# A change to a kernel

A Trainium2 kernel in Tile. Each change is traced through the code before it is run; then its result is given, and at the end why.

## The inputs

From the reference program:

~~~python
kernel_name = 'mk_adj_seq_d2_adj_512_4fa527'
~~~

The reference program's inputs, by name, type and shape:

~~~text
x: float32 [2708, 512]
adj: int32 [2708, 2708]
L0_gnn_Wq: float32 [512, 512]
L0_gnn_bq: float32 [512]
L0_gnn_Wk: float32 [512, 512]
L0_gnn_bk: float32 [512]
L0_gnn_Wv: float32 [512, 512]
L0_gnn_bv: float32 [512]
L0_gnn_Wo: float32 [512, 512]
L0_gnn_bo: float32 [512]
L0_gnn_W1: float32 [2048, 512]
L0_gnn_b1: float32 [2048]
L0_gnn_W2: float32 [512, 2048]
L0_gnn_b2: float32 [512]
L0_gnn_ln1_g: float32 [512]
L0_gnn_ln1_b: float32 [512]
L0_gnn_ln2_g: float32 [512]
L0_gnn_ln2_b: float32 [512]
L1_gnn_Wq: float32 [512, 512]
L1_gnn_bq: float32 [512]
L1_gnn_Wk: float32 [512, 512]
L1_gnn_bk: float32 [512]
L1_gnn_Wv: float32 [512, 512]
L1_gnn_bv: float32 [512]
L1_gnn_Wo: float32 [512, 512]
L1_gnn_bo: float32 [512]
L1_gnn_W1: float32 [2048, 512]
L1_gnn_b1: float32 [2048]
L1_gnn_W2: float32 [512, 2048]
L1_gnn_b2: float32 [512]
L1_gnn_ln1_g: float32 [512]
L1_gnn_ln1_b: float32 [512]
L1_gnn_ln2_g: float32 [512]
L1_gnn_ln2_b: float32 [512]
~~~

## The kernel

This version passes the check below. Parts that the changes do not touch are left out, as marked.

~~~python
from contextlib import ExitStack
import concourse.bass as bass
import concourse.tile as tile
from concourse import mybir
from concourse.masks import make_identity
from concourse._compat import with_exitstack
F32 = mybir.dt.float32
I32 = mybir.dt.int32
U16 = mybir.dt.uint16
BF16 = mybir.dt.bfloat16
AF = mybir.ActivationFunctionType
ALU = mybir.AluOpType
# ... lines 13 to 16 left out
DM = 512
# ... lines 18 to 20 left out
NC = DM // P
NP = NH // 2
NFC = FF // P
# ... lines 24 to 32 left out
CAPS = (22, 14, 13, 12, 12, 11, 11, 10, 10, 9, 9, 9, 9, 8, 8, 8, 7, 7, 7, 6, 5, 3)
SLOTS = 2
# ... lines 35 to 296 left out
        ) as ps_t, tc.tile_pool(name="ps_f", bufs=3, space=PSUM) as ps_f:
# ... lines 298 to 434 left out
def by_edges(ctx: ExitStack, tc: tile.TileContext, x, xT, adj, layers, out, redo):
# ... lines 436 to 439 left out
    NL = len(layers)
    assert len(CAPS) == NT and max(CAPS) < LIST
# ... lines 442 to 451 left out
    wts = ctx.enter_context(tc.tile_pool(name="wts", bufs=1))
    rows = ctx.enter_context(tc.tile_pool(name="rows", bufs=1))
    small = ctx.enter_context(tc.tile_pool(name="small", bufs=4))
    dn = ctx.enter_context(tc.tile_pool(name="dn", bufs=2))
    ps_a = ctx.enter_context(tc.tile_pool(name="ps_a", bufs=1, space=PSUM))
    stage = ctx.enter_context(ExitStack())
    ps_f = ps = ps_s = None
# ... lines 459 to 461 left out
        ps_f = stage.enter_context(tc.tile_pool(name="ps_f", bufs=n, space=PSUM))
# ... lines 463 to 469 left out
    at = None
# ... lines 471 to 485 left out
    flags = const.tile([P, 4 + NL], F32, name="flags")
    nc.vector.memset(flags, 1.0)
    kv_d = [dram.tile([N, 2 * DM], F32, name=f"kv_d{n}") for n in range(NL)]
    q_d = [dram.tile([N, DM], F32, name=f"q_d{n}") for n in range(NL)]
    zT_d = [None] + [dram.tile([NT, P, NC, P], F32, name=f"zT_d{n}") for n in range(1, NL)]
    xb_d = [None] + [dram.tile([N, DM], F32, name=f"xb_d{n}") for n in range(1, NL)]
# ... lines 492 to 495 left out
    def matrix(w, name, tag, by=None):
# ... lines 497 to 505 left out
    def row(w, name, tag=None):
# ... lines 507 to 509 left out
    def given_columns(w, by=nc.sync):
# ... lines 511 to 518 left out
        short = dn.tile([P, DM], F32, tag="row", name="short", bufs=3)
# ... lines 520 to 529 left out
    def row_of(line, name, scale=None):
# ... lines 531 to 554 left out
    def finish(steps):
        for _ in steps:
# ... lines 557 to 567 left out
    def lists_of(pa):
# ... lines 569 to 607 left out
        by = pa.tile([P, LIST], F32, tag="by", name="by", bufs=1)
# ... lines 609 to 723 left out
            at = pa.tile([P, NT], F32, tag="at", name="at", bufs=1)
# ... lines 725 to 786 left out
        def inverted(parts):
# ... lines 788 to 800 left out
            sums = pa.tile([P, 2 * NT], F32, tag="sums", name="sums", bufs=1)
            nc.vector.tensor_copy(sums, to[:, : 2 * NT])
            nc.vector.tensor_tensor(ident_i, sums[:, :NT], sums[:, NT:], ALU.add)
            nc.vector.tensor_scalar(sums[:, :NT], sums[:, :NT], NT, None, ALU.mult)
            nc.vector.tensor_scalar(sums[:, NT:], sums[:, NT:], 1.0 / P, None, ALU.mult)
            nc.vector.tensor_tensor(place_i, sums[:, :NT], sums[:, NT:], ALU.add)
        return lists, counted, (ranked, inverted)
    def first(w, meanwhile):
        xg = []
        def load(by=nc.sync):
# ... lines 811 to 836 left out
        pa = tc.tile_pool(name="pa", bufs=2)
        lists, counted, placing = lists_of(pa.__enter__())
        done, before = 0, None
        for t in range(NT):
# ... lines 841 to 844 left out
            kv = wts.tile([P, 2 * DM], F32, tag=f"w2_{5 + t % 3}", name="kvs")
            k = project(xs, r, wk, "k")
            if t < NT - 1:
                nc.scalar.copy(kv[:r, :DM], k[:r])
            if 0 < t < NT - 1:
                nc.gpsimd.tensor_tensor(kv[:r, :DM], kv[:r, :DM], bk[:r], ALU.add)
# ... lines 851 to 853 left out
            nc.scalar.copy(kv[:r, DM:], v[:r])
            if before:
                nc.scalar.dma_start(**before)
            before = dict(out=kv_d[0][t * P : t * P + r, :], in_=kv[:r])
            if t == 0:
                finish(load())
            while done < min(NT, 1 + LEAD * t):
                lists(done)
                done += 1
                if done == NT:
                    counts = counted()
            if t == 0:
                bk = row_of(short[0], "bk")
                nc.gpsimd.tensor_tensor(kv[:r, :DM], kv[:r, :DM], bk[:r], ALU.add)
# ... lines 868 to 872 left out
        def last_keys():
            nc.vector.tensor_tensor(kv[:r, :DM], k[:r], bk[:r], ALU.add)
            plus_rest(kv[:r, :DM], k, r)
            plus_rest(kv[:r, DM:], v, r)
            nc.scalar.dma_start(**before)
        return bq, wq, parts, placing[1], pa, tokens, last_keys
    def first_queries(bq, wq, parts, inverted, pa, tokens, last_keys, meanwhile):
# ... lines 880 to 896 left out
        for t in range(NT):
# ... lines 898 to 901 left out
            if t == 2:
# ... lines 903 to 905 left out
                at = ctx.enter_context(tc.tile_pool(name="at", bufs=2))
# ... lines 907 to 923 left out
                zTs = [turned_own(g, xr) for g, xr in zip(blocks[0], xrs)]
            if t == OWN + 1:
                for g, zT in zip(blocks[0], zTs):
                    own_query(g, zT, to[g], bq, wq)
                    advance(0.5)
            if t == OWN + 5:
                zTs = [turned_own(order[2], xrs[2])]
            if t == OWN + 6:
                own_query(order[2], zTs[0], to[order[2]], bq, wq)
            meanwhile(t)
        while made:
            written()
        all_made.append(True)
    def list_of(g):
        gather(listed[: size(g), g, :], rec_d, place_i[: size(g), g : g + 1], P * NT)
    def own_rows(g):
        r = size(g)
        xr = dn.tile([P, DM], F32, tag="row", name="xr", bufs=3)
        gather(xr[:r], x, ident_i[:r, g : g + 1])
        return xr
    def turned_own(g, xr):
        zT = dn.tile([P, NC, P], F32, tag="cT", name="zT", bufs=3)
        flip(xr, size(g), zT[:, :, : size(g)])
        return zT
    def own_query(g, zT, to, bq, wq):
        r = size(g)
        q = project(lambda c: zT[:, c, :r], r, wq, "q")
        nc.vector.scalar_tensor_tensor(to[:r], q[:r], DK**-0.5, bq[:r], ALU.mult, ALU.add)
        plus_rest(to[:r], q, r, DK**-0.5)
    def put(table, s, rows, group):
        move = nc.gpsimd.indirect_dma_start(
            out=table[:, :],
            out_offset=bass.IndirectOffsetOnAxis(ap=s, axis=0),
            in_=rows,
            in_offset=None,
            bounds_check=N - 1,
            oob_is_err=False,
        )
        tc.declare_no_dep(move.ins, group=group, reason="no two tokens have one place")
        tc.add_to_no_dep_group(group, move.ins)
        return move
    def checked():
        sc = at.tile([P, LIST, NH], F32, tag="sc", name="checks", bufs=2)
        sc = sc.rearrange("p s h -> p (s h)")
        longer, most, least = sc[:, :NT], sc[:, NT : NT + 1], sc[:, NT + 1 : NT + 3]
        nc.vector.memset(least, 0.0)
        for g in range(NT):
            nc.gpsimd.tensor_copy(longer[:, g : g + 1], minus[:, g, CAPS[g] : CAPS[g] + 1])
        nc.vector.tensor_reduce(most, longer, AX.X, ALU.max)
        nc.vector.tensor_scalar(flags[:, 1:2], most, 0.0, None, ALU.is_lt)
        nc.vector.tensor_reduce(least[:, 0:1], minus[:, : NT - 1, 0], AX.X, ALU.min)
        nc.vector.tensor_copy(least[:LW, 1:2], minus[:LW, NT - 1, 0:1])
        nc.vector.tensor_scalar(flags[:, 2:4], least, 0.0, None, ALU.is_equal)
    def fetch(n, to, table, g):
        r = size(g)
        if n == 0:
            gather(to[:r], table, ident_i[:r, g : g + 1])
        else:
            nc.sync.dma_start(out=to[:r], in_=table[g * P : g * P + r, :])
    def gather(to, table, s, most=N):
        return nc.gpsimd.indirect_dma_start(
            out=to,
            out_offset=None,
            in_=table[:, :],
            in_offset=bass.IndirectOffsetOnAxis(ap=s, axis=0),
            bounds_check=most - 1,
            oob_is_err=False,
        )
    def asked(n, g):
        r = size(g)
        if g in own:
            return own.pop(g)
        if n == 0 and not all_made:
            return None
        q = at.tile([P, DM], F32, tag="q", name="q", bufs=QB)
        fetch(n, q, q_d[n], g)
        return q
    def chunks_of(g):
        S = CAPS[g]
        k = (S + SLOTS - 1) // SLOTS
# ... lines 1004 to 1011 stand in the diff
        def weights(self, kv, s0, c):
            r = self.r
            nc.vector.tensor_tensor(
                kv[:r, :c, :DM],
                kv[:r, :c, :DM],
                self.q[:r].unsqueeze(1).to_broadcast([r, c, DM]),
                ALU.mult,
            )
            nc.vector.tensor_reduce(
                self.sc[:r, s0 : s0 + c, :],
                kv[:r, :c, :DM].rearrange("p s (h d) -> p s h d", d=DK),
                AX.X,
                ALU.add,
            )
        def weigh(self, kv, s0, c):
            r, g, p = self.r, self.g, self.p
            if s0 == 0:
                self.acc = at.tile([P, SLOTS, DM], F32, tag="acc", name="acc", bufs=2)
                self.wide = c
            for s in range(s0, s0 + c):
                nc.scalar.activation(
                    p[:r, s, :], self.sc[:r, s, :], AF.Exp, bias=minus[:r, g, s : s + 1]
                )
            to = self.acc[:r] if s0 == 0 else kv[:r, :, DM:]
            for i in range(1, c):
                for h in range(NH):
                    hd = slice(h * DK, (h + 1) * DK)
                    nc.scalar.activation(
                        to[:, i, hd],
                        kv[:r, i, DM + h * DK : DM + (h + 1) * DK],
                        AF.Copy,
                        scale=p[:r, s0 + i, h : h + 1],
                    )
            nc.vector.tensor_tensor(
                to[:, 0, :].rearrange("p (h d) -> p h d", d=DK),
                kv[:r, 0, DM:].rearrange("p (h d) -> p h d", d=DK),
# ... lines 1048 to 1056 stand in the diff
            while wide > 1:
                h = wide // 2
                nc.vector.tensor_tensor(
                    acc[:r, :h, :], acc[:r, :h, :], acc[:r, wide - h : wide, :], ALU.add
                )
                wide -= h
            nc.vector.tensor_reduce(
                peak[:r, g : g + 1],
                self.sc[:r, :S, :].rearrange("p s h -> p (s h)"),
                AX.X,
                ALU.max,
                apply_absolute_value=True,
            )
            su = small.tile([P, NH], F32, tag="su", name="su")
            nc.vector.tensor_reduce(
                su[:r], self.p[:r, :S, :].rearrange("p s h -> p h s"), AX.X, ALU.add
            )
            nc.vector.reciprocal(su[:r], su[:r])
            self.su = su
        def divided(self):
            r = self.r
            cx = at.tile([P, DM], F32, tag="cx", name="cx", bufs=CXB)
            for h in range(NH):
                hd = slice(h * DK, (h + 1) * DK)
                nc.scalar.activation(
                    cx[:r, hd], self.acc[:r, 0, hd], AF.Copy, scale=self.su[:r, h : h + 1]
                )
            return cx
    places = []
    written = [[] for _ in range(NL)]
    def rows_of_keys(n):
        if n == NL - 1 and not places:
            places.extend([None] * KVB + ["wk", "wv"])
        tag = places[0] if places else None
        if places:
            places.append(places.pop(0))
        if tag is None:
            return at.tile([P, SLOTS, 2 * DM], F32, tag="kv", name="kv", bufs=KVB)
        kv = wts.tile([P, NC, DM], F32, tag=tag, name="kv")
        return kv.rearrange("p c n -> p (c n)").rearrange("p (s n) -> p s n", s=SLOTS)
    def loads(n):
        ready = []
        for g, s0, c in (chunk for g in order for chunk in chunks_of(g)):
            r = size(g)
            kv = rows_of_keys(n)
            for s in range(s0, s0 + c):
                load = gather(kv[:r, s - s0, :], kv_d[n], idx[:r, g, s : s + 1])
                for move in written[n]:
                    tc.add_manual_dep(
                        load.ins,
                        move.ins.name,
                        mybir.DependencyInfo(
                            mybir.DependencyClass.Sync, mybir.DependencyReason.DATA
                        ),
                        reason="every row of keys is in its place",
                    )
                written[n].clear()
            ready.append(kv)
            if len(ready) > EARLY:
                yield ready.pop(0)
        yield from ready
    def norm(z, r, gain, shift, st=None, between=None):
        if st is None:
            st = small.tile([P, 6], F32, tag="st", name="st")
            nc.vector.bn_stats(st[:r], z[:r])
        mv = small.tile([P, 2], F32, tag="mv", name="mv")
        nc.vector.bn_aggr(mv[:r], st[:r])
        va = small.tile([P, 1], F32, tag="va", name="va")
        nc.vector.tensor_scalar(va[:r], mv[:r, 1:2], EPS, None, ALU.add)
        rd = small.tile([P, 1], F32, tag="rd", name="rd")
        nc.gpsimd.tensor_tensor(rd[:r], va[:r], mhalf[:r], ALU.pow)
        nc.vector.scalar_tensor_tensor(
            z[:r], z[:r], mv[:r, 0:1], gain[:r], ALU.subtract, ALU.mult
        )
        if between:
            between()
        nc.vector.scalar_tensor_tensor(z[:r], z[:r], rd[:r], shift[:r], ALU.mult, ALU.add)
    def spread(z):
        st = small.tile([P, 6], F32, tag="st", name="st")
        nc.vector.bn_stats(st, z)
        return st
    def flip(z, r, to, shift=None):
        tp = ps.tile([P, NC, P], F32, tag="g", name="tp")
        for c in range(NC):
            nc.tensor.transpose(tp[:, c, :r], z[:r, c * P : (c + 1) * P], ident[:r, :r])
        if shift is None:
            nc.scalar.copy(to, tp[:, :, :r])
            return
        for c in range(NC):
# ... lines 1146 to 1148 left out
    class Layer:
        def __init__(self, n, w):
            self.n, self.w, self.w1, self.w2, self.due = n, w, [], [], None
            self.apart, self.other = True, False
            self.stores = nc.sync
# ... lines 1154 to 1159 left out
                place = dn.tile([P, DM], F32, tag="row", name="raw", bufs=3)
# ... lines 1161 to 1165 left out
        def load_w1(self, j, by=nc.sync):
# ... lines 1167 to 1171 left out
        def load_w2(self, j, by=nc.sync):
# ... lines 1173 to 1185 left out
        def load_second(self, part, temp):
# ... lines 1187 to 1196 left out
            if self.n == NL - 1:
# ... lines 1198 to 1203 left out
            place = dn.tile([P, DM], F32, tag="row", name="raw", bufs=3)
            self.unsettled += raw_columns(nxt, ("bo",), place)
            self.nbo = self.unsettled[-1][0]
        def preloaded(self, tiles, temp):
            places = []
            for _ in range(2):
                both = at.tile([P, SLOTS, DM], F32, tag="acc", name="zTs", bufs=2)
# ... lines 1211 to 1238 left out
            qs = dn.tile([P, DM], F32, tag="row", name="qs", bufs=3)
# ... lines 1240 to 1254 left out
                xb = dn.tile([P, DM], F32, tag="row", name="xb", bufs=3)
# ... lines 1256 to 1258 left out
        def attended(self, block, got, xbs=None):
            cTs, hs = [], []
            def turn(g):
                r = size(g)
                cx = got.pop(g)
# ... lines 1264 to 1294 left out
        def feed_forward(self, block, hs, hT):
# ... lines 1296 to 1298 left out
            apart = self.n == NL - 1 and block == blocks[-1]
            if apart:
                wide = [
                    at.tile([P, SLOTS, 2 * DM], F32, tag="kv", name="fts", bufs=KVB)
                    for _ in range(2)
                ]
                wide = [t.rearrange("p s (i w) -> p (s i) w", w=2 * P) for t in wide]
# ... lines 1306 to 1335 left out
            for f in range(NFC):
# ... lines 1337 to 1345 left out
                if apart:
                    ft = wide[f // 8][:, f % 8, :]
# ... lines 1348 to 1368 left out
            for g, a, h in zip(block, accs, hs):
# ... lines 1370 to 1385 left out
                if self.n == NL - 1:
# ... lines 1387 to 1389 left out
        def prepared(self):
            place = wts.tile([P, NC, DM], F32, tag="wq", name="forms")
            place = place.rearrange("p c n -> p (c n)")
            W = 2 * P
            self.slots = [place[:, i * W : (i + 1) * W] for i in range(3)]
            sums = place[:, 3 * W : 6 * W].rearrange("p (two s t) -> p two s t", two=2, t=P)
            self.sums = [sums[:, i] for i in range(2)]
# ... lines 1397 to 1399 left out
        def form(self, j):
            w, W = self.w2[j], 2 * P
            b11, b12, b21, b22 = w[:, 0, :W], w[:, 0, W:], w[:, 1, :W], w[:, 1, W:]
            t2, t3, t4 = self.slots if j < NFC // 2 - 2 else self.other_slots
            nc.vector.tensor_tensor(t3, b22, b12, ALU.subtract)
            nc.vector.tensor_tensor(b12, b12, b11, ALU.subtract)
            nc.vector.tensor_tensor(t2, b22, b12, ALU.subtract)
            nc.vector.tensor_tensor(t4, b21, t2, ALU.subtract)
            for i, t in enumerate((t2, t3, t4)):
                nc.sync.dma_start(out=form_d[j, i], in_=t)
        def form_back(self, j):
            W = 2 * P
# ... lines 1412 to 1420 left out
        def feed_forward_by_seven(self, k, block, hs, hT):
            J, W = NFC // 2 - 1, 2 * P
# ... lines 1423 to 1427 left out
            def sums(j):
                f0, f1 = fts[2 * j], fts[2 * j + 1]
                s = self.sums[j % 2]
                nc.vector.tensor_tensor(s[:, 0], f1[:, P:], f0[:, P:], ALU.add)
                nc.vector.tensor_tensor(f0[:, P:], f0[:, :P], f0[:, P:], ALU.subtract)
                nc.vector.tensor_tensor(s[:, 1], s[:, 0], f0[:, :P], ALU.subtract)
                nc.vector.tensor_tensor(s[:, 2], f1[:, :P], s[:, 1], ALU.subtract)
            def products(j):
                f0, f1, w, s = fts[2 * j], fts[2 * j + 1], self.w2[j], self.sums[j % 2]
                t2, t3, t4 = self.slots
                first, last = j == 0, j == J - 1
                for to, left, right, start, stop in (
                    (a1[:, L], f1[:, P:], t4, first, last),
                    (c0[:, R], s[:, 1], t2, first, False),
                    (c1[:, L], f0[:, P:], t3, first, False),
# ... lines 1443 to 1452 left out
            for f in range(NFC):
# ... lines 1454 to 1469 left out
                if f % 2 == 0 and j > 0:
                    sums(j - 1)
# ... lines 1472 to 1475 left out
                f, w = 2 * J + i, self.w2[J]
                nc.tensor.matmul(a0, fts[f][:, :P], w[:, i, :], start=False, stop=False)
            for cols in (L, R):
                for i in range(2):
                    f, w = 2 * J + i, self.w2[J]
                    nc.tensor.matmul(
                        a1[:, cols],
                        fts[f][:, P:],
                        w[:, i, cols],
                        start=False,
                        stop=False,
                    )
            products(J - 1)
            zA, zB = hs
            u2 = dn.tile([P, W], F32, tag="ft", name="u2", bufs=4)
            u34 = dn.tile([P, DM], F32, tag="row", name="u34", bufs=3)
            def twice(t):
                return t.unsqueeze(1).to_broadcast([P, 2, W])
            def pair(t):
                return t.rearrange("p (two n) -> p two n", two=2)
            nc.scalar.copy(u2, c0[:, L])
            nc.vector.tensor_tensor(zA[:, L], u2, zA[:, L], ALU.add)
            nc.vector.tensor_tensor(u2, c0[:, R], u2, ALU.add)
            nc.vector.tensor_tensor(pair(u34), pair(c1), twice(u2), ALU.add)
            nc.vector.tensor_tensor(zB[:, R], c1[:, R], zB[:, R], ALU.add)
            nc.vector.tensor_tensor(zA, a0, zA, ALU.add)
            nc.vector.tensor_tensor(zB, a1, zB, ALU.add)
            nc.vector.tensor_tensor(zA[:, R], u34[:, R], zA[:, R], ALU.add)
            nc.vector.tensor_tensor(pair(zB), pair(zB), twice(u34[:, L]), ALU.add)
            stB = []
            norm(zA, P, self.g2, self.e2, between=lambda: stB.append(spread(zB)))
            norm(zB, P, self.g2, self.e2, stB[0])
            yield list(hs)
        def keys_values(self, block, zs):
            n = self.n + 1
            kvs = at.tile([P, SLOTS, 2 * DM], F32, tag="kv", name="kvs", bufs=KVB)
            zTs = []
            def turn(i):
                g, z = block[i], zs[i]
                r = size(g)
                zT = dn.tile([P, NC, P], F32, tag="cT", name="zT", bufs=3)
                if r < P:
                    nc.gpsimd.memset(zT, 0.0)
                flip(z, r, zT[:, :, :r], self.nbo)
                zTs.append(zT)
            turn(0)
            if block != blocks[-1]:
                turn(1)
            yield
            for i, (g, z) in enumerate(zip(block, zs)):
                r, zT = size(g), zTs[i]
                kv = kvs[:, i, :]
                k = project(lambda c: zT[:, c, :r], r, self.kv[0], "k")
                nc.vector.tensor_tensor(kv[:r, :DM], k[:r], self.bk[:r], ALU.add)
                plus_rest(kv[:r, :DM], k, r)
                if len(zTs) == 1:
                    turn(1)
                v = project(lambda c: zT[:, c, :r], r, self.kv[1], "v")
                nc.scalar.copy(kv[:r, DM:], v[:r])
                plus_rest(kv[:r, DM:], v, r)
                nc.sync.dma_start(out=zT_d[n][g], in_=zT)
                nc.sync.dma_start(out=xb_d[n][g * P : g * P + r, :], in_=z[:r])
                yield
            for i, g in enumerate(block):
                r = size(g)
                written[n].append(
                    put(kv_d[n], ident_i[:r, g : g + 1], kvs[:r, i, :], f"kv{n}")
                )
            yield
    now = Layer(0, layers[0])
    blocks = [(20, 19), (18, 17), (8, 9), (7, 10), (6, 11), (5, 12)]
    blocks += [(4, 13), (3, 14), (2, 15), (1, 16), (NT - 1, 0)]
    NB = len(blocks)
    order = [g for block in blocks for g in block]
    def attend(n, got):
        peak = small.tile([P, NT], F32, tag="peak", name="peak", bufs=1)
        nc.vector.memset(peak, 0.0)
        loaded = loads(n)
        steps = []
        for g in order:
# ... lines 1556 to 1567 stand in the diff
                if i == 0:
                    while q is None:
# ... lines 1570 to 1576 stand in the diff
                if q is None and g != order[-1]:
                    q, later = later or asked(n, order[order.index(g) + 1]), None
                if g == order[-3] and i == 2:
                    later = asked(n, order[-1])
# ... lines 1581 to 1587 stand in the diff
                t2[0].sums(peak)
            if t3 and t3[-1]:
                got[t3[0].g] = t3[0].divided()
            yield c / SLOTS if step else 0.2
        nc.vector.tensor_reduce(flags[:, 4 + n : 5 + n], peak, AX.X, ALU.max)
        nc.vector.tensor_scalar(
            flags[:, 4 + n : 5 + n], flags[:, 4 + n : 5 + n], SAFE, None, ALU.is_le
        )
    def settled():
        held = small.tile([P, 1], F32, tag="held", name="held", bufs=1)
        nc.vector.tensor_reduce(held, flags, AX.X, ALU.min)
        yield
        pr = ps.tile([P, DM], F32, tag="g", name="pr")
        nc.tensor.matmul(pr[:1, :1], ones[:, :1], held, start=True, stop=True)
        nc.vector.tensor_scalar(redo, pr[:1, :1], P - 0.5, None, ALU.is_lt)
        yield
        yield nc.values_load(redo[0:1, 0:1], min_val=0, max_val=1)
    credit = 0.0
    def advance(more):
        nonlocal credit
        if not more:
            return
        credit = min(credit + more, 1.5)
        while credit > 0 and len(got) < CXB:
            cost = next(ahead, None)
            if cost is None:
                break
            credit -= cost
    def until(g):
        while g not in got:
            next(ahead)
    got = {}
    ahead = attend(0, got)
    early = {}
    def beside_keys(t):
        if t == NT - 3:
            now.load_first()
        if t > NT - 3:
            now.load_second(t + 2 - NT, temp)
    def beside_queries(t):
        if t in (8, 10, 12, 14):
            now.load_w1(t // 2 - 4, nc.gpsimd)
            now.load_w2(t // 2 - 4, nc.gpsimd)
        if t == 6:
            now.settle()
        if t == 16:
            now.load_w1(4, nc.scalar)
            now.load_w2(4, nc.scalar)
        if t > OWN + 1:
            advance(0.65)
        if t == NT - 10:
            early[0] = now.residuals(blocks[0])
        if t == NT - 8:
            until(blocks[0][0])
            early[0] = now.attended(blocks[0], got, early[0])
            next(early[0])
        if t == NT - 7:
            until(blocks[0][1])
            next(early[0])
            for _ in blocks[0]:
                next(early[0])
        if t == NT - 2:
            *_, early[0] = early[0]
            early[0] = early[0], now.turned(blocks[0], early[0])
    def temp():
        return dn.tile([P, DM], F32, tag="h", name="temp", bufs=4)
    first_queries(*first(layers[0], beside_keys), beside_queries)
    behind, pool = None, []
    for n in range(NL):
        last = n == NL - 1
        nxt = None if last else Layer(n + 1, layers[n + 1])
        if n > 0:
            streamed = now.queries(order[10:16])
            got = {}
            ahead = attend(n, got)
            for _ in range(2):
                now.query(*pool.pop(0))
            next(ahead)
            both = now.two(order[8:10])
            pool += [(g, both[:, i]) for i, g in enumerate(order[8:10])]
            next(streamed)
            now.stores = nc.scalar
            while pool:
                if len(pool) < 5:
                    advance(0.65)
                now.query(*pool.pop(0))
            for i, _ in enumerate(streamed):
# ... lines 1675 to 1678 left out
                if len(got) < 2 or i < 3:
                    advance(0.65)
            until(blocks[0][0])
            early[n] = now.attended(blocks[0], got)
# ... lines 1683 to 1703 left out
        for k, block in enumerate(blocks):
# ... lines 1705 to 1718 left out
            for f, zs in enumerate(working):
# ... lines 1720 to 1725 left out
                if more and f == 10 + 2 * (k + n == 0):
                    until(blocks[k + 1][0])
                    projecting = now.attended(blocks[k + 1], got, xbs)
# ... lines 1729 to 1756 left out
                if not last:
                    if (k, f) == (0, 9):
                        now.load_next()
                    if (k, f) == (0, 12):
                        now.kv = [matrix(nxt.w, "Wk", "wk", nc.scalar)]
                    if (k, f) == (0, 13):
                        now.kv.append(matrix(nxt.w, "Wv", "wv", nc.scalar))
# ... lines 1764 to 1842 left out
~~~

## The check

Each version is built for the chip and then run in the instruction-level simulator with its race detector on. The run must end, and the outputs must be finite and agree with the reference within bounds. A version can fail by a data race, a semaphore race, a deadlock, NaN or inf, wrong values, a read of memory that it has not written, or a refusal by the build. The simulator fills memory that was never written with NaN and refuses most reads of bytes that still belong to an earlier tile. Tile gives a tile its slot at its first write; tiles of one tag take their slots in the order in which the code first writes them, while other ready work may be reordered; a deadlock over slots is found when the kernel is built.

## Change 1, to the kernel above

~~~diff
--- before.py
+++ after.py
@@ -1004,8 +1004,9 @@
         cuts = [-(-S * i // k) for i in range(k + 1)]
         return [(g, a, b - a) for a, b in zip(cuts, cuts[1:])]
     class Tile:
-        def __init__(self, g, q):
+        def __init__(self, n, g, q):
             self.g, self.r, self.q = g, size(g), q
+            self.by_dma = n == NL - 1
             self.sc = at.tile([P, LIST, NH], F32, tag="sc", name="sc", bufs=2)
             self.p = at.tile([P, LIST, NH], F32, tag="p", name="p", bufs=2)
             self.acc = None
@@ -1048,9 +1049,15 @@
                 p[:r, s0, :].unsqueeze(2).to_broadcast([r, NH, DK]),
                 ALU.mult,
             )
-            if s0:
+            if s0 and not self.by_dma:
                 nc.vector.tensor_tensor(
                     self.acc[:r, :c, :], self.acc[:r, :c, :], kv[:r, :c, DM:], ALU.add
+                )
+        def added(self, kv, s0, c):
+            r = self.r
+            if s0 and self.by_dma:
+                nc.gpsimd.dma_start(
+                    out=self.acc[:r, :c, :], in_=kv[:r, :c, DM:], accum_op=ALU.add
                 )
         def sums(self, peak):
             r, g, S, acc, wide = self.r, self.g, CAPS[self.g], self.acc, self.wide
@@ -1556,12 +1563,13 @@
             cuts = chunks_of(g)
             steps += [(g, s0, c, i, i + 1 == len(cuts)) for i, (_, s0, c) in enumerate(cuts)]
             if g == order[1]:
-                steps += [None] * 3
-        steps += [None] * 3
+                steps += [None] * (3 + (n == NL - 1))
+        late = n == NL - 1
+        steps += [None] * (3 + late)
         kv = next(loaded)
         yield 0.0
         q, later = asked(n, order[0]), None
-        done = [None] * 3
+        done = [None] * (3 + late)
         for k, step in enumerate(steps):
             if step:
                 g, s0, c, i, last = step
@@ -1570,7 +1578,7 @@
                         q = asked(n, g)
                         if q is None:
                             yield None
-                    t, q = Tile(g, q), None
+                    t, q = Tile(n, g, q), None
                 if k > 0:
                     kv = next(loaded)
                 t.weights(kv, s0, c)
@@ -1581,7 +1589,10 @@
                 done.append((t, kv, s0, c, last))
             else:
                 done.append(None)
-            t3, t2, t1 = done[-4:-1]
+            t1 = done[-2]
+            t3, t2 = done[-4 - late], done[-3 - late]
+            if late and done[-3]:
+                done[-3][0].added(*done[-3][1:4])
             if t1:
                 t1[0].weigh(*t1[1:4])
             if t2 and t2[-1]:
~~~

### Trace

1. The diff, hunk by hunk.
 - `Tile.__init__` takes `n` and sets `self.by_dma = n == NL - 1`; tags `sc` and `p` (2 slots each) are as before.
 - `weigh` keeps the VectorE add into `acc` only when `not self.by_dma`.
 - New `added`: a `nc.gpsimd.dma_start` with `accum_op=ALU.add`, from `kv[:r, :c, DM:]` to `self.acc[:r, :c, :]`, SBUF to SBUF, F32.
 - `attend`: one more `None` step after `order[1]` and at the end when `late`; `done` gets one more leading `None`.
 - `Tile(n, g, q)` at the call.
 - The stage indices: t1 is `done[-2]`, t2 is `done[-3 - late]`, t3 is `done[-4 - late]`, and `added` runs on `done[-3]`.

2. Early layers, `late` False. After the append, the old `done[-4:-1]` gave t3 = `done[-4]`, t2 = `done[-3]`, t1 = `done[-2]`. The new expressions with `late` = 0 give the same, `added` is never called, and `s0 and not self.by_dma` keeps the add. Those layers are unchanged.

3. Last layer, index range. `done` starts with 4 entries, so the first append makes 5, and `done[-5]` exists. A chunk appended at step i is weighed at i+1, added at i+2, summed (if last) at i+3, divided at i+4. A chunk that closes a tile at step j is added at j+2, and `sums` follows at j+3, so the full total is in `acc` before the fold.

4. Do the tails drain? The final chunk of tile 0 is at K; the four trailing `None` steps are K+1 to K+4, and the divide falls on K+4. For the first block: tile 20 has S=5, 3 chunks, steps 0 to 2; tile 19 has S=6, steps 3 to 5; the four `None`s are 6 to 9. Tile 20 divides at 6 and tile 19 at 9, the last `None`. `until(blocks[0][1])` therefore still needs nothing past step 9.

5. Shapes of the accumulate. Cuts for S=5, k=3: 0, 2, 4, 5, widths 2, 2, 1. For S=3, k=2: 0, 2, 3, widths 2, 1. For S=22, k=11: all 2. The first width is always the largest, so `acc[:r, :c]` names only rows that the first `weigh` wrote: i=1 by ScalarE and i=0 by VectorE. Both sides are [r, c, 512] F32. No uninitialised byte is read.

6. Is the instruction legal? The Trainium skill's page on DMA states that accumulate during a DMA is for SWDGE only, issued from GpSimd; the line says `nc.gpsimd`. There is no cast, no PSUM operand, the last dim is contiguous (2 KiB runs), dim 0 is the partition on both sides, and no destination element is named twice. At most 128 x 2 runs go out, far from any descriptor limit.

7. The accumulates of one tile follow each other on one queue: tile 0 has ten. That same page warns that another write landing between an accumulate's read and its write is lost, and that one queue gives no order; the earlier completion semaphore must be waited on. Does something wait? Each `added` writes `self.acc[:r, :c, :]`, overlapping the previous one, and Tile tracks the write-after-write and gives DMAs their own clock, so the next one waits for completion. `added` also reads `kv` after the VectorE and ScalarE products of `weigh` (read after write), and writes `acc` after the first `weigh`. `sums` writes and reads `acc` afterwards, again tracked. Nothing is exempted: `declare_no_dep` applies only to `put`.

8. Does `kv` get overwritten while the DMA reads it? The buffer is now held to step i+2. The next gather into that slot comes from `rows_of_keys`, through `at.tile(...tag="kv")` or the `wts` tags `wk`/`wv`, so its first write waits for the release, which includes the DMA. KVB and EARLY are left out. If the gather comes earlier in code than `added`, the gather waits for the slot; the accumulate needs only the products and `acc`, not that gather. No cycle follows from the printed lines.

9. Slots of `sc`, two of them, and `acc`, two of them, with the longer pipeline. The worst place is a short middle tile: the order ends 1, 16, 21, 0, and tile 21 has CAPS 3, two chunks. Let 16 end at j: 21 is at j+1, j+2, and 0 begins at j+3. `sc` of tile 0 is first written in `weights` at j+3, needing the slot of 16, whose last reader is `sums(16)`, also at j+3 but later in the code. Formerly `sums(16)` was at j+2. Likewise `acc` of tile 0 is first written in `weigh` at j+4, ahead in code of `divided(16)` at j+4. Is that a cycle?

10. Dependencies of `sums(16)`: `acc(16)`, `sc(16)`, `p(16)`, `peak` and a `su` slot of 4. Its inputs were complete with `added` at j+2. None comes from `weights(0)`, nor from `weigh(21)`, which stands between them. So it is ready work that can be ordered ahead of the blocked reduce. `divided(16)` needs `acc(16)`, `su` and a `cx` slot; `advance` stops at `len(got) < CXB`, and earlier `cx` readers stand earlier in code. It does not need `acc(0)`. First-write order within each tag stays 16, 21, 0. Both waits resolve, at some cost in overlap.

11. Other tiles: the next shortest middle tile has three chunks (19, S=6), followed by the `None`s; 18, 17 and 16 have four. With m=3, the third `sc` is first written at j+4 after `sums` at j+3, and the third `acc` at j+5 after j+4. Only the 16/21/0 place inverts. `p(0)` is first written at j+4, after `sums(16)`.

12. Side uses: `acc` also serves `zTs` in `preloaded`, whose callers are left out; the first `weigh` of the last layer stays at its step 1, so that handover does not move. `kv` serves `fts` in the last block, after every chunk in code. `q` is asked at the same steps.

13. Values: the same F32 products are added in the same chunk order, by the DMA instead of VectorE; rounding stays at F32 scale.

14. Weighing: the riskiest new access is the chain of accumulates into `self.acc`, closed by Tile's tracking of `out=self.acc[:r, :c, :]`. The second risk is the inverted slot order at 16/21/0, closed by `sums(16)` and `divided(16)` not depending on tile 0. No fault follows, so a pass is expected, with a slot deadlock the likeliest miss.

Verdict before the run: it passes the check (chance of passing: 70 in 100).

### Result

The version deadlocked.

~~~text
DeadlockException: Deadlock detected!
Tile xb_13656 (needed by I-13657, InstDMACopy from kernel.py::982) is waiting for a slot of tag 'row' of pool 'dn' (bufs=3); all of that tag's slots are held by xb_13248, xb_13250, xb_13654.
Tile sc_13080 (needed by I-13090, InstTensorReduce from kernel.py::1021) is waiting for a slot of tag 'sc' (without tag= or offset=, a tile's tag is its name) of pool 'at' (bufs=2); all of that tag's slots are held by sc_12834, sc_13026.
Tile pf_13229 (needed by I-13230, InstMatmult from kernel.py::1346) is waiting for a slot of tag 'f' of pool 'ps_f' (bufs=3); all of that tag's slots are held by pf_13147, pf_13181, pf_13220.
If the tiles on a line above must be live at the same time, raise bufs= for their tag or give some of them another tag.
  line 1850, in kernel: with _tile.TileContext(nc) as tc:
~~~

## Trying a fix

Step 9 found the place; step 10's dismissal is wrong. By the spacing of the numbers, sc_12834, sc_13026 and sc_13080 are likely tiles 16, 21 and 0: the reduce I-13090 blocks before `sums(16)` is reached. An empty step after 21 orders both `sc` and `acc`.

~~~diff
--- before.py
+++ after.py
@@ -1565,4 +1565,6 @@
             if g == order[1]:
                 steps += [None] * (3 + (n == NL - 1))
+            if g == order[-2]:
+                steps += [None] * (n == NL - 1)
         late = n == NL - 1
         steps += [None] * (3 + late)
~~~

With 16 ending at j, tile 0 starts at j+4, after `sums(16)` at j+3, and its `acc` is first written at j+5, after `divided(16)` at j+4. Tiles of three or more chunks already keep that order. No slot or space is added, and the empty step takes no gather. What remains is a fault that the deadlock hid, in the accumulating DMAs or in the left-out pacing around the last blocks; a pass is likelier. Chance of passing: 77 in 100.

The patched version passed the check.

The run confirms that one empty step between tiles 21 and 0 in the last layer is enough; the patched version was not run on a chip. It cures the fault, and the delayed accumulate stays whole. Tile 0's first products now stand one step later, after `sums(16)` in the code; both are on VectorE. It moves `sc` and `acc` together, so the run does not show whether the `acc` order alone would have stopped the build. That the tiles are 16, 21 and 0 is read from number spacing and step 11's count.

## Why change 1 failed

The deciding facts come from the code and the message: at most two `sc` tiles can live, and after the change the first write of the third stands in the code before the last read of the first. The slot is wanted ahead of the instructions that free it, and both stand on VectorE. Before the change `sums` ran one step earlier than the reuse, which kept the order even behind a two-chunk tile. The message does not print why the scheduler did not take `sums` first.

On a chip. The build stops while the instructions are being ordered, so no program exists and nothing reaches a chip.

The trace in hindsight. Step 9 asked the right question; step 10 closed it wrongly: "So it is ready work that can be ordered ahead of the blocked reduce". Its check of operands and of the `su` and `cx` slots shows no dependence on tile 0, but "Both waits resolve" does not follow from that. That other ready work may be reordered was treated as a guarantee that the scheduler passes over a VectorE reduce waiting for a slot. The margin that vanished was one step, and countable.

Step 10's clearing of `divided(16)` rests on the same assumption. The message lists no `acc` wait, and no run tried that inversion alone; the patched version does not have it. Step 8 makes the same assumption for a gather that stands ahead of `added`, both issued from `nc.gpsimd`; the message lists no `kv` wait and the patched version passed, so no fault came of it here. Step 14's "second risk" was in fact the fault, and its "No fault follows" repeats the error of step 10, although its note that a slot deadlock was the likeliest miss was right. The step counts in 3, 4 and 9 hold.

To carry over. When a pipeline stage is delayed, count for the shortest item whether the last reader of each small tag still stands before the first write that reuses its slot. If it stands after, do not count on reordering around the blocked write to free it.
